# A change to a kernel

A Trainium2 kernel in raw Bass. Each change is traced through the code before it is run; then its result is given, and at the end why.

## The inputs

From the reference program:

~~~python
kernel_name = 'mk_macaron_d1_jaxref_r8_b9f0d4'
~~~

The reference program's inputs, by name, type and shape:

~~~text
L0_attn_x: float32 [4, 512, 128]
L0_attn_Wq: float32 [128, 128]
L0_attn_Wv: float32 [128, 128]
L0_attn_Wo: float32 [128, 128]
L0_attn_Wg: float32 [128, 128]
L0_attn_beta: float32 [16]
L0_attn_ln_gamma: float32 [128]
L0_attn_ln_beta: float32 [128]
L0_ffn_w_router: float32 [128, 8]
L0_ffn_w1: float32 [8, 128, 512]
L0_ffn_b1: float32 [8, 512]
L0_ffn_w2: float32 [8, 512, 128]
L0_ffn_b2: float32 [8, 128]
~~~

## The kernel

This version passes the check below. Parts that the changes do not touch are left out, as marked.

~~~python
from contextlib import ExitStack
import concourse.bass as bass
from concourse import mybir
ALU = mybir.AluOpType
ACT = mybir.ActivationFunctionType
AX_X = mybir.AxisListType.X
F32 = mybir.dt.float32
F16 = mybir.dt.float16
I32 = mybir.dt.int32
I16 = mybir.dt.int16
P = 128
H = 128
T = 2048
NT = T // P
SEQ = 512
NG = T // SEQ
TG = SEQ // P
E = 8
F = 512
# ... lines 20 to 26 stand in the diff
EPS = 1e-5
ROUND = 1.5 * 2.0 ** 23
# ... lines 29 to 41 stand in the diff
        def bank(name):
            return ctx.enter_context(nc.psum_tensor(name, [P, 512], F32))
        def sem(name):
            return ctx.enter_context(nc.semaphore(name))
        def sems(name, n):
# ... lines 47 to 55 stand in the diff
        W1 = sb("W1", [P, E, W1C])
        W2 = sb("W2", [P, E, FC * H])
        B2 = sb("B2", [P, E, H])
        AW = sb("AW", [P, A_END])
        CST = sb("CST", [P, C_END])
        HALF = sb("HALF", [P, D_END], F16)
# ... lines 62 to 67 stand in the diff
        rstd = sb("rstd", [P, NT])
        std = sb("std", [P, NT])
        neg_half = sb("neg_half", [P, TG])
        nmr = sb("nmr", [P, NT])
        nmean = sb("nmean", [P, NT])
        router = sb("router", [P, E])
# ... lines 74 to 82 left out
        hot = sb("hot", [P, E, NR], F16)
        run = sb("run", [P, E, NR], F16)
        full = sb("full", [P, NR, E])
        opened = sb("opened", [P, NT, E])
        shift = sb("shift", [P, NT, E])
        fresh = sb("fresh", [P, NT, E])
# ... lines 89 to 106 stand in the diff
        past = sb("past", [P, NT * E])
        past_n = sb("past_n", [P, 1])
        expert_of_tile = sb("expert_of_tile", [P, 1], I32)
# ... lines 110 to 115 left out
        decay_t = sb("decay_t", [P, 1])
        decay = sb("decay", [P, 1])
        decay_row = sb("decay_row", [P, SEQ])
# ... lines 119 to 121 left out
        sq = sb("sq", [P, 2, SEQ])
        dg = sb("dg", [P, 2, SEQ])
# ... lines 124 to 129 stand in the diff
        psH = [bank("psH0"), bank("psH1")]
        psY = bank("psY")
        psD, psV, psQ, psG = bank("psD"), bank("psV"), bank("psQ"), bank("psG")
# ... lines 133 to 149 stand in the diff
        pow_sb, rw_ps, rw_sb = sem("pow_sb"), sem("rw_ps"), sem("rw_sb")
        logit_ps = sem("logit_ps")
        zs_sb, ez_sb, run_sb, rank_ps = sems("zs_sb", 2), sems("ez_sb", 2), sems("run_sb", 2), sems("rank_ps", 2)
        exp_sb, hot_sb, row_ps, row_sb = sems("exp_sb", 2), sems("hot_sb", 2), sems("row_ps", 2), sems("row_sb", 2)
        xn_out = sems("xn_out", 2)
        w1_sb = sems("w1_sb", 2)
        xg_in = sems("xg_in", NJ)
# ... lines 157 to 160 left out
        add_sb, out_st = sem("add_sb"), sem("out_st")
        dt_sb, wo_sb, wr_ps = sem("dt_sb"), sem("wo_sb"), sem("wr_ps")
        v_ps, q_ps, g_ps, scan_sb, yq_sb = sem("v_ps"), sem("q_ps"), sem("g_ps"), sem("scan_sb"), sem("yq_sb")
        d_ps, gate_sb, sq_sb, dg_sb = sem("d_ps"), sem("gate_sb"), sem("sq_sb"), sem("dg_sb")
        std_sb = sem("std_sb")
        r_ps, r_sb, beta_ps, beta_sb = sem("r_ps"), sem("r_sb"), sem("beta_ps"), sem("beta_sb")
        vy_ps, vy_sb, ry_sb, o_ps = sem("vy_ps"), sem("vy_sb"), sem("ry_sb"), sem("o_ps")
        s_free, x2_sb = sem("s_free"), sem("x2_sb")
# ... lines 169 to 215 stand in the diff
                if n == 1:
                    nc.gpsimd.tensor_tensor(std[:, c], vare[:, c], rstd[:, c], ALU.mult).then_inc(std_sb, 1)
            def rsqrt_y(b):
                pool.wait_ge(vy_sb, b + 1)
                nc.gpsimd.tensor_tensor(rstd_y[:, b % 2, :], vary[:, b % 2, :], neg_half[:, :],
                                        ALU.pow).then_inc(ry_sb, 1)
            def gather(k):
                pool.wait_ge(row_sb[k], 1)
                pool.wait_ge(xn_out[k], 16 * NG)
                for j in range(NJ):
# ... lines 226 to 270 stand in the diff
                                                bias=nmr[:, t:t + 1])
                if part[-1] == TG - 1:
                    last.then_inc(xn1_sb if n == 1 else xn_sb[n // 2], 1)
# ... lines 274 to 279 left out
            def silu_gate(b):
                act.wait_ge(g_ps, b + 1)
                if b >= 2:
                    act.wait_ge(dg_sb, b - 1)
                    act.wait_ge(o_ps, b - 1)
                nc.scalar.activation(gate[:, b % 2, :], psG[:, :], ACT.Silu).then_inc(gate_sb, 1)
# ... lines 286 to 305 stand in the diff
            for b in range(NG):
                square(b)
                if b + 1 < NG:
                    silu_gate(b + 1)
# ... lines 310 to 318 stand in the diff
        @block.tensor
        def _(pe):
            def keep_warm(n, bank_):
                for _ in range(n):
                    nc.tensor.matmul(bank_[:, :], idle[:, 0:P], idle[:, :], start=True, stop=True)
            def turn_x(source, g, bank_, sem_):
                for i in range(TG):
# ... lines 326 to 351 stand in the diff
                    pe.wait_ge(xg_sb[k], j)
                nc.tensor.transpose(psT[:, 0:P], xg[:, j, :], ident).then_inc(xg_ps[k], 1)
            def up(k, j):
                pe.wait_ge(w1_sb[k], j + 1)
                pe.wait_ge(xg_sb[k], j + 1)
                if j >= 2:
                    pe.wait_ge(h_sb[k], (j - 1) * FC)
                for c in range(FC):
                    last = nc.tensor.matmul(psH[j % 2][:, c * P:(c + 1) * P], w1c[:, j % RING, c * P:(c + 1) * P],
                                            xgt[:, j % HRING, :], start=True, stop=True)
                last.then_inc(h_ps[k], 1)
            def down(k, j):
# ... lines 364 to 366 left out
                for c in range(FC):
                    pe.wait_ge(h_sb[k], j * FC + (c + 1))
                    last = nc.tensor.matmul(psY[:, 0:H], hid[:, j % 2, c * P:(c + 1) * P],
                                            W2[:, bass.ds(e, 1), c * H:(c + 1) * H].rearrange("p e n -> p (e n)"),
                                            start=(c == 0), stop=(c == FC - 1))
# ... lines 372 to 382 stand in the diff
                if j + 1 < NJ:
                    up(k, j + 1)
                if k == 0 and j == 0:
                    pe.wait_ge(w2_in, 16)
                down(k, j)
            def open_(b):
                pe.wait_ge(xn1_sb, b + 1)
# ... lines 390 to 403 stand in the diff
                    pe.wait_ge(sq_sb, b)
                    pe.wait_ge(dg_sb, b)
                nc.tensor.matmul(psD[:, :], CST[:, C_CENTER:C_CENTER + P], yq[:, b % 2, :],
                                 start=True, stop=True).then_inc(d_ps, 1)
            def route_part(b):
                if b:
                    pe.wait_ge(s_free, b)
                else:
                    pe.wait_ge(y_sb[0], NJ)
                for i in range(TG):
                    last = nc.tensor.matmul(psS[:, S_R + i * E:S_R + (i + 1) * E], XT[:, b, i * P:(i + 1) * P],
                                            router[:, :], start=True, stop=True)
                last.then_inc(r_ps, 1)
# ... lines 417 to 436 left out
            def out_gamma(b):
                pe.wait_ge(dg_sb, b + 1)
                if b:
                    pe.wait_ge(x2_sb, b)
                for i in range(TG - 1):
                    out_part(psC, i * HX, wo_gamma, dg, b, i)
                pe.wait_ge(vy_sb, b + 1)
# ... lines 444 to 483 stand in the diff
                tile(1, j)
        @block.vector
        def _(dve):
            steps = [0]
            def mark(ins):
                steps[0] += 1
                ins.then_inc(order, 1)
                return steps[0]
            def step(ins):
                dve.wait_ge(order, mark(ins))
            def over(ap, n):
                return ap.unsqueeze(2).broadcast_to([ap.shape[0], ap.shape[1], n])
# ... lines 496 to 505 stand in the diff
                    last = v.bn_aggr(mv[:, g * TG + i, :], bns[:, i, :])
                step(last)
                v.tensor_scalar(nmean[:, g * TG:(g + 1) * TG], mv[:, g * TG:(g + 1) * TG, 0], -1.0, None, ALU.mult)
                v.tensor_scalar(vare[:, g * TG:(g + 1) * TG], mv[:, g * TG:(g + 1) * TG, 1], EPS, None,
                                ALU.add).then_inc(var_sb[n], 1)
            def choose(got, t0, t1):
                c, n = slice(t0, t1), t1 - t0
                step(v.tensor_reduce(rmax[:, c], got, AX_X, ALU.max))
                step(v.tensor_tensor(z[:, c, :], got, over(rmax[:, c], E), ALU.subtract))
                step(v.scalar_tensor_tensor(key[:, c, :], z[:, c, :], 0.0, rows(CST[:, C_DEC:C_DEC + E], n),
                                            ALU.is_equal, ALU.mult))
# ... lines 517 to 525 stand in the diff
                dve.wait_ge(order, chosen)
# ... lines 527 to 534 stand in the diff
                now, before = full[:, 1:NR, :], full[:, 0:NT, :]
                flat = "p t e -> p (t e)"
                step(v.tensor_scalar(now, counts, 0.5 - 0.5 / P, ROUND, ALU.add, ALU.add))
# ... lines 538 to 583 stand in the diff
                step(v.tensor_scalar(half_w[:, :], prob[:, :], 0.5, None, ALU.mult))
# ... lines 585 to 600 stand in the diff
            def start_ffn(k):
# ... lines 602 to 613 stand in the diff
                if j + 3 < NJ:
                    fetch_w1(k, j + 3)
                finish(k, j)
            def combine(k, t):
# ... lines 618 to 643 stand in the diff
            def apply_gate(b):
                u = b % 2
                dve.wait_ge(gate_sb, b + 1)
                dve.wait_ge(d_ps, b + 1)
                dve.wait_ge(sq_sb, b + 1)
                v.tensor_tensor(dg[:, u, :], psD[:, :], gate[:, u, :], ALU.mult).then_inc(dg_sb, 1)
# ... lines 650 to 665 left out
            def add_gamma(b):
# ... lines 667 to 676 left out
                dve.wait_ge(order, last_tile)
# ... lines 678 to 735 stand in the diff
                    combined = mark(last)
                add_gamma(b)
                if b == 0:
                    dve.wait_ge(order, combined)
# ... lines 740 to 766 stand in the diff
    const[:, C_DEC:C_DEC + E] = E - np.arange(E)
# ... lines 768 to 783 stand in the diff
    }
    nc = bacc.Bacc("TRN2", target_bir_lowering=False, num_devices=1)
    args = [nc.dram_tensor(n, v.shape, mybir.dt.from_np(v.dtype), kind="ExternalInput").ap()
            for n, v in arrays.items()]
# ... lines 788 to 791 stand in the diff
~~~

## The check

Each version is built for the chip and then run in the instruction-level simulator with its race detector on. The run must end, and the outputs must be finite and agree with the reference within bounds. A version can fail by a data race, a semaphore race, a deadlock, NaN or inf, wrong values, a read of memory that it has not written, or a refusal by the build. The simulator fills memory that was never written with NaN and refuses most reads of bytes that still belong to an earlier tile.

## Change 1, to the kernel above

~~~diff
--- before.py
+++ after.py
@@ -20,7 +20,7 @@
 FC = F // P
 NJ = NT + E - 1
 READY = [t + E for t in range(NT)]
-RING = 4
+RING = 6
 HRING = 4
 W1C = F + FC
 HX = H + E
@@ -29,13 +29,15 @@
 NR = NT + 1
 C_ID, C_CENTER, C_DEC, C_LANE, C_ONE = 0, 128, 256, 264, 265
 C_TURN = 266
-C_END = C_TURN + NT * E
-D_TRI, D_SHARE, D_MASK, D_TOK = 0, 128, 256, 256 + E * NR
+C_ROUTER = C_TURN + NT * E
+C_EPS = C_ROUTER + E
+C_END = C_EPS + 1
+D_TRI, D_SHARE, D_ONES, D_MASK, D_TOK = 0, 128, 256, 384, 384 + E * NR
 D_END = D_TOK + NT
 S_BETA, S_GAMMA, S_R, S_VAR = 0, HX, 2 * HX, 2 * HX + TG * E
-A_Q, A_V, A_G, A_O, A_OT, A_GAMMA, A_BETA, A_DECAY, A_ROUTER = 0, 128, 256, 384, 512, 640, 641, 642, 643
-A_END = A_ROUTER + E
-def program(nc, x, w1, b2, w2, attn, const, half, out):
+A_Q, A_V, A_G, A_O, A_OT, A_GAMMA, A_BETA, A_DECAY = 0, 128, 256, 384, 512, 640, 641, 642
+A_END = A_DECAY + 1
+def program(nc, x, xt, w1, b2, w2, attn, const, half, out):
     with ExitStack() as ctx:
         def sb(name, shape, dt=F32):
             return ctx.enter_context(nc.sbuf_tensor(name, shape, dt))
@@ -47,9 +49,9 @@
             return [sem(f"{name}{i}") for i in range(n)]
         xn_dram = [nc.dram_tensor(f"xn_rows{k}", [T, H], F32, kind="Internal").ap() for k in range(2)]
         y_dram = [nc.dram_tensor(f"y_rows{k}", [NJ * P, H], F32, kind="Internal").ap() for k in range(2)]
-        xn_rows = [d.rearrange("(t p) h -> p t h", p=P) for d in xn_dram]
-        x_rows = x.rearrange("(t p) h -> p t h", p=P)
-        out_rows = out.rearrange("(t p) h -> p t h", p=P)
+        xn_rows = [d.rearrange("(p t) h -> p t h", p=P) for d in xn_dram]
+        x_rows = x.rearrange("(p t) h -> p t h", p=P)
+        out_rows = out.rearrange("(p t) h -> p t h", p=P)
         X = sb("X", [P, NT, HX])
         XN = sb("XN", [P, NT, H])
         XT = sb("XT", [P, NG, SEQ])
@@ -62,6 +64,7 @@
         ident = CST[:, C_ID:C_ID + P]
         tri = HALF[:, D_TRI:D_TRI + P]
         share = HALF[:, D_SHARE:D_SHARE + P]
+        ones = HALF[:, D_ONES:D_ONES + P]
         bns = sb("bns", [P, TG, 6])
         mv = sb("mv", [P, NT, 2])
         vare = sb("vare", [P, NT])
@@ -89,18 +92,17 @@
         newer = sb("newer", [P, E, NR])
         older = sb("older", [P, E, NR])
         limit = sb("limit", [P, E, NT])
-        jump = sb("jump", [P, E, NT])
         late = sb("late", [P, E, NT])
         moved = sb("moved", [P, E, NT])
         place = sb("place", [P, E, NT])
-        slot = sb("slot", [P, NT])
         slot_row = sb("slot_row", [P, NT], I32)
         slot_i = sb("slot_i", [P, NT], I16)
         lane_i = sb("lane_i", [P, NT], I16)
         tile_i = sb("tile_i", [P, NT], I16)
         idle = sb("idle", [P, 512], F16)
-        iota_h = sb("iota_h", [P, P, NT], I16)
-        lane_oh = sb("lane_oh", [P, P, NT], F16)
+        iota_lane = sb("iota_lane", [P, P, TG], I16)
+        iota_tile = sb("iota_tile", [P, NJ, NT], I16)
+        lane_oh = sb("lane_oh", [P, NG, P, TG], F16)
         tile_oh = sb("tile_oh", [P, NJ, NT], F16)
         tile_tok = sb("tile_tok", [P, NJ, NT], F16)
         row_of_slot = sb("row_of_slot", [P, NJ], I32)
@@ -124,6 +126,7 @@
         wo_gamma = sb("wo_gamma", [P, HX])
         wo_beta = sb("wo_beta", [P, HX])
         act_probe = sb("act_probe", [P, 1])
+        sums = sb("sums", [P, 2, TG])
         vary = sb("vary", [P, 2, TG])
         rstd_y = sb("rstd_y", [P, 2, TG])
         psT = bank("psT")
@@ -133,17 +136,16 @@
         psB, psC, psS = psH[0], psH[1], psY
         def turn_bank(b):
             return psT if b else psD
-        def first_turn_bank(g):
-            return (psT, psH[0], psH[1], psY)[g]
         def logit_bank(g):
-            return (psD, psV, psQ, psG)[g]
+            return (psD, psQ)[g // 2]
         psRank, psRow = psV, psG
-        x_in = sems("x_in", NG)
+        x_in, xt_in = sems("x_in", 2), sems("xt_in", 2)
         w1_in, b2_in = sem("w1_in"), sem("b2_in")
         w2_in, aw_in, cst_in, half_in = sem("w2_in"), sem("aw_in"), sem("cst_in"), sem("half_in")
         order = sem("order")
-        iota_sb, nh_set, idle_sb, hot_set = sem("iota_sb"), sem("nh_set"), sem("idle_sb"), sem("hot_set")
+        iota_sb, nh_set, idle_sb = sem("iota_sb"), sem("nh_set"), sem("idle_sb")
         var_sb, rstd_sb = sems("var_sb", 3), sems("rstd_sb", 3)
+        sum_sb = sem("sum_sb")
         xn_sb = sems("xn_sb", 2)
         xn1_sb = sem("xn1_sb")
         xt_ps, xt_sb = sems("xt_ps", 3), sems("xt_sb", 3)
@@ -169,47 +171,53 @@
         block = ctx.enter_context(nc.Block())
         @block.sync
         def _(sp):
-            def load_x(g):
-                sp.dma_start(X[:, g * TG:(g + 1) * TG, 0:H], x_rows[:, g * TG:(g + 1) * TG, :]).then_inc(x_in[g], 16)
-            def store_xn(k, g):
-                sp.wait_ge(xn_sb[k], g + 1)
-                sp.dma_start(xn_rows[k][:, g * TG:(g + 1) * TG, :],
-                             XN[:, g * TG:(g + 1) * TG, :]).then_inc(xn_out[k], 16)
+            def load_xt(u):
+                sp.dma_start(XT[:, 2 * u:2 * u + 2, :].rearrange("p g n -> p (g n)"),
+                             xt[:, 2 * u * SEQ:(2 * u + 2) * SEQ]).then_inc(xt_in[u], 16)
+            def load_x(u):
+                c = slice(2 * u * TG, (2 * u + 2) * TG)
+                sp.dma_start(X[:, c, 0:H], x_rows[:, c, :]).then_inc(x_in[u], 16)
+            def store_xn(g):
+                sp.wait_ge(xn_sb[1], g + 1)
+                sp.dma_start(xn_rows[1][:, g * TG:(g + 1) * TG, :],
+                             XN[:, g * TG:(g + 1) * TG, :]).then_inc(xn_out[1], 16)
             def store_y(k, j):
                 sp.wait_ge(y_sb[k], j + 1)
                 sp.dma_start(y_dram[k][j * P:(j + 1) * P, :], ys[:, j, :]).then_inc(y_out[j], 16)
-            def store_out(n, t0, t1):
-                sp.wait_ge(add_sb, n)
+            def store_out(t0, t1):
+                sp.wait_ge(add_sb, t1)
                 sp.dma_start(out_rows[:, t0:t1, :], X[:, t0:t1, 0:H]).then_inc(out_st, 16)
-            load_x(0)
             sp.dma_start(CST[:, :], const).then_inc(cst_in, 16)
-            for g in range(1, NG):
-                load_x(g)
-            sp.dma_start(AW[:, :], attn).then_inc(aw_in, 16)
+            for u in range(2):
+                load_xt(u)
             sp.dma_start(HALF[:, :], half).then_inc(half_in, 16)
-            sp.dma_start(W1[:, :, :].rearrange("p e n -> p (e n)"), w1).then_inc(w1_in, 16)
-            for g in range(NG):
-                store_xn(0, g)
-            sp.dma_start(W2[:, :, :].rearrange("p e n -> p (e n)"), w2).then_inc(w2_in, 16)
+            for u in range(2):
+                load_x(u)
+            sp.dma_start(W1[:, :, :], w1.rearrange("e p n -> p e n")).then_inc(w1_in, 16)
+            sp.dma_start(W2[:, :, :], w2.rearrange("e p n -> p e n")).then_inc(w2_in, 16)
             sp.dma_start(B2[:, :, :].rearrange("p e n -> p (e n)"), b2.partition_broadcast(P)).then_inc(b2_in, 16)
             for j in range(NJ):
                 store_y(0, j)
             for g in range(NG):
-                store_xn(1, g)
+                store_xn(g)
             for j in range(NJ):
                 store_y(1, j)
-            for b in range(NG - 1):
-                store_out(b + 1, b * TG, (b + 1) * TG)
-            store_out(NG, (NG - 1) * TG, NT - 1)
-            store_out(NG + 1, NT - 1, NT)
-            sp.wait_ge(out_st, 16 * (NG + 1))
+                if j == 20:
+                    store_out(0, 4)
+            store_out(4, 8)
+            store_out(8, NT - 1)
+            store_out(NT - 1, NT)
+            sp.wait_ge(out_st, 16 * NG)
         @block.gpsimd
         def _(pool):
             pows = [0]
             def rsqrt_x(n, g):
                 pows[0] += 1
                 c = slice(g * TG, (g + 1) * TG)
-                pool.wait_ge(var_sb[n], g + 1)
+                if n != 1 and g == NG - 1:
+                    pool.wait_ge(sum_sb, 4 * (n // 2) + 4)
+                else:
+                    pool.wait_ge(var_sb[n], g + 1)
                 nc.gpsimd.tensor_tensor(rstd[:, c], vare[:, c], neg_half[:, :], ALU.pow).then_inc(pow_sb, 1)
                 pool.wait_ge(pow_sb, pows[0])
                 nc.gpsimd.tensor_tensor(nmr[:, c], nmean[:, c], rstd[:, c], ALU.mult).then_inc(rstd_sb[n], 1)
@@ -226,45 +234,66 @@
                     pool.indirect_dma_start(out=xg[:, j, :], out_offset=None, in_=xn_dram[k],
                                             in_offset=bass.IndirectOffsetOnAxis(ap=row_of_slot[:, j:j + 1], axis=0)
                                             ).then_inc(xg_in[j], 16)
-            def gather_back(k, b):
-                for t in range(b * TG, (b + 1) * TG):
+            def gather_back(k, t0, t1):
+                for t in range(t0, t1):
                     for j in range(READY[t - 1] if t else 0, READY[t]):
                         pool.wait_ge(y_out[j], 16 * (k + 1))
                     pool.indirect_dma_start(out=yg[:, t, :], out_offset=None, in_=y_dram[k][0:READY[t] * P, :],
                                             in_offset=bass.IndirectOffsetOnAxis(ap=slot_row[:, t:t + 1], axis=0)
                                             ).then_inc(yg_in[t], 16)
             nc.gpsimd.memset(neg_half[:, :], -0.5).then_inc(nh_set, 1)
-            nc.gpsimd.iota(iota_h[:, :, :], [[1, P], [0, NT]], channel_multiplier=0).then_inc(iota_sb, 1)
+            nc.gpsimd.iota(iota_tile[:, :, :], [[1, NJ], [0, NT]], channel_multiplier=0)
+            nc.gpsimd.iota(iota_lane[:, :, :], [[1, P], [0, TG]], channel_multiplier=0).then_inc(iota_sb, 1)
             pool.wait_ge(nh_set, 1)
-            for g in range(NG):
+            for g in (0, 1, 3, 2):
                 rsqrt_x(0, g)
             gather(0)
-            gather_back(0, 0)
-            gather_back(0, 1)
+            gather_back(0, 0, 9)
             rsqrt_x(1, 0)
-            gather_back(0, 2)
+            gather_back(0, 9, 13)
             rsqrt_x(1, 1)
-            gather_back(0, 3)
+            gather_back(0, 13, 15)
             rsqrt_x(1, 2)
+            gather_back(0, 15, NT)
             rsqrt_y(0)
             rsqrt_x(1, 3)
             for b in range(NG - 1):
+                rsqrt_y(b + 1)
                 rsqrt_x(2, b)
-                rsqrt_y(b + 1)
             rsqrt_x(2, NG - 1)
             gather(1)
-            for b in range(NG):
-                gather_back(1, b)
+            gather_back(1, 0, NT)
         @block.scalar
         def _(act):
+            def store_xn(g):
+                act.wait_ge(xn_sb[0], (1, 2, 4, 3)[g])
+                act.dma_start(xn_rows[0][:, g * TG:(g + 1) * TG, :],
+                              XN[:, g * TG:(g + 1) * TG, :]).then_inc(xn_out[0], 16)
             def evacuate(n, g, bank_):
                 act.wait_ge(xt_ps[n], g + 1)
                 nc.scalar.copy(XT[:, g, :], bank_[:, :]).then_inc(xt_sb[n], 1)
+            def last_stats(k):
+                c = slice((NG - 1) * TG, NT)
+                for i in range(TG):
+                    last = nc.scalar.activation(sq[:, 0, i * H:(i + 1) * H], X[:, (NG - 1) * TG + i, 0:H], ACT.Identity,
+                                                accum_out=sums[:, 0, i:i + 1])
+                last.then_inc(sum_sb, 1)
+                act.wait_ge(sum_sb, 4 * k + 1)
+                nc.scalar.activation(nmean[:, c], sums[:, 0, :], ACT.Copy, scale=-1.0 / H).then_inc(sum_sb, 1)
+                act.wait_ge(sum_sb, 4 * k + 2)
+                for i in range(TG):
+                    t = (NG - 1) * TG + i
+                    last = nc.scalar.activation(sq[:, 1, i * H:(i + 1) * H], X[:, t, 0:H], ACT.Square,
+                                                bias=nmean[:, t:t + 1], accum_out=sums[:, 1, i:i + 1])
+                last.then_inc(sum_sb, 1)
+                act.wait_ge(sum_sb, 4 * k + 3)
+                nc.scalar.activation(vare[:, c], sums[:, 1, :], ACT.Identity, scale=1.0 / H,
+                                     bias=CST[:, C_EPS:C_EPS + 1]).then_inc(sum_sb, 1)
             def softmax_exp(k):
                 act.wait_ge(zs_sb[k], 1)
                 nc.scalar.activation(ez[:, :, :], zs[:, :, :], ACT.Exp).then_inc(ez_sb[k], 1)
             def normalise(n, g, part=range(TG)):
-                act.wait_ge(rstd_sb[n], g + 1)
+                act.wait_ge(rstd_sb[n], (1, 2, 4, 3)[g] if n == 0 else g + 1)
                 for i in part:
                     t = g * TG + i
                     last = nc.scalar.activation(XN[:, t, :], X[:, t, 0:H], ACT.Identity, scale=rstd[:, t:t + 1],
@@ -286,20 +315,27 @@
             def square(b):
                 act.wait_ge(d_ps, b + 1)
                 nc.scalar.activation(sq[:, b % 2, :], psD[:, :], ACT.Square).then_inc(sq_sb, 1)
-            act.wait_ge(aw_in, 16)
-            nc.scalar.activation(decay_t[:, :], AW[:, A_DECAY:A_DECAY + 1], ACT.Tanh, scale=0.5).then_inc(dt_sb, 1)
-            for g in range(NG):
-                evacuate(0, g, first_turn_bank(g))
+            act.wait_ge(cst_in, 16)
+            act.wait_ge(x_in[1], 16)
+            last_stats(0)
+            for g in (0, 1, 3, 2):
                 normalise(0, g)
+                store_xn(g)
+            act.dma_start(AW[:, :], attn).then_inc(aw_in, 16)
             softmax_exp(0)
-            nc.scalar.activation(act_probe[:, :], AW[:, A_DECAY:A_DECAY + 1], ACT.Silu)
+            nc.scalar.activation(act_probe[:, :], CST[:, C_ONE:C_ONE + 1], ACT.Silu)
             for j in range(NJ):
                 hidden(0, j)
+                if j == 3:
+                    act.wait_ge(aw_in, 16)
+                    nc.scalar.activation(decay_t[:, :], AW[:, A_DECAY:A_DECAY + 1], ACT.Tanh,
+                                         scale=0.5).then_inc(dt_sb, 1)
+                if j == 19:
+                    normalise(1, 0, (0, 1))
                 if j == 20:
-                    normalise(1, 0, (0, 1))
+                    normalise(1, 0, (2, 3))
                 if j == 21:
-                    normalise(1, 0, (2, 3))
-            evacuate(1, 0, turn_bank(0))
+                    evacuate(1, 0, turn_bank(0))
             normalise(1, 1)
             silu_gate(0)
             evacuate(1, 1, turn_bank(1))
@@ -310,9 +346,14 @@
                 if b + 2 < NG:
                     normalise(1, b + 2)
                     evacuate(1, b + 2, turn_bank(b + 2))
-                if b:
-                    normalise(2, b - 1)
-            normalise(2, NG - 1)
+                if b == 2:
+                    normalise(2, 0)
+            normalise(2, 1)
+            normalise(2, 2)
+            act.wait_ge(x2_sb, NG)
+            act.wait_ge(s_free, NG)
+            last_stats(1)
+            normalise(2, 3)
             softmax_exp(1)
             for j in range(NJ):
                 hidden(1, j)
@@ -326,26 +367,28 @@
                     last = nc.tensor.transpose(bank_[:, i * P:(i + 1) * P], source[:, g * TG + i, 0:H], ident)
                 last.then_inc(sem_, 1)
             def route(g):
-                pe.wait_ge(xt_sb[0], g + 1)
+                pe.wait_ge(xt_in[g // 2], 16)
                 for i in range(TG):
-                    last = nc.tensor.matmul(logit_bank(g)[:, i * E:(i + 1) * E], XT[:, g, i * P:(i + 1) * P],
+                    col = (g % 2 * TG + i) * E
+                    last = nc.tensor.matmul(logit_bank(g)[:, col:col + E], XT[:, g, i * P:(i + 1) * P],
                                             router[:, :], start=True, stop=True)
                 last.then_inc(logit_ps, 1)
             def slot_table(k):
                 pe.wait_ge(run_sb[k], 1)
                 ranks = psRank[:, 0:E * NT].rearrange("p (e t) -> p e t", e=E)
-                nc.tensor.matmul(ranks, share, run[:, :, 0:NT], start=True, stop=False)
+                nc.tensor.matmul(ranks, ones, run[:, :, 0:NT], start=True, stop=False)
                 nc.tensor.matmul(ranks, tri, hot[:, :, 1:NR], start=False, stop=True)
                 nc.tensor.matmul(psRank[:, E * NT:2 * E * NT].rearrange("p (t e) -> p t e", t=NT), share,
                                  run[:, :, 1:NR].rearrange("p e t -> p t e"), start=True, stop=True
                                  ).then_inc(rank_ps[k], 1)
-                keep_warm(8, psH[0])
-                pe.wait_ge(hot_sb[k], 1)
+                keep_warm(28, psH[0])
                 for t in range(NT):
-                    last = nc.tensor.matmul(psRow[:, 0:NJ], lane_oh[:, :, t], tile_tok[:, :, t],
+                    if t % TG == 0:
+                        pe.wait_ge(hot_sb[k], 2 + t // TG)
+                    last = nc.tensor.matmul(psRow[:, 0:NJ], lane_oh[:, t // TG, :, t % TG], tile_tok[:, :, t],
                                             start=(t == 0), stop=(t == NT - 1))
                 last.then_inc(row_ps[k], 1)
-                keep_warm(14, psH[0])
+                keep_warm(12, psH[0])
             def turn(k, j):
                 pe.wait_ge(xg_in[j], 16 * (k + 1))
                 if j:
@@ -372,11 +415,11 @@
                 last.then_inc(y_ps[k], 1)
             def start_ffn(k):
                 pe.wait_ge(exp_sb[k], 1)
-                if k == 0:
-                    pe.wait_ge(wo_sb, 1)
                 turn(k, 0)
+                keep_warm(2, psV)
+                up(k, 0)
                 turn(k, 1)
-                up(k, 0)
+                keep_warm(2, psV)
             def tile(k, j):
                 if j + 2 < NJ:
                     turn(k, j + 2)
@@ -390,14 +433,18 @@
                 if b > 1:
                     pe.wait_ge(xt_sb[1], b)
                 turn_x(XN, b, turn_bank(b), xt_ps[1])
-            def project(b):
+            def project(b, bank_, col, sem_, free):
                 pe.wait_ge(xt_sb[1], b + 1)
-                for bank_, col, sem_, free in ((psV, A_V, v_ps, scan_sb), (psQ, A_Q, q_ps, yq_sb),
-                                               (psG, A_G, g_ps, gate_sb)):
-                    if b:
-                        pe.wait_ge(free, b)
-                    nc.tensor.matmul(bank_[:, :], AW[:, col:col + H], XT[:, b, :],
-                                     start=True, stop=True).then_inc(sem_, 1)
+                if b:
+                    pe.wait_ge(free, b)
+                nc.tensor.matmul(bank_[:, :], AW[:, col:col + H], XT[:, b, :],
+                                 start=True, stop=True).then_inc(sem_, 1)
+            def project_v(b):
+                project(b, psV, A_V, v_ps, scan_sb)
+            def project_q(b):
+                project(b, psQ, A_Q, q_ps, yq_sb)
+            def project_g(b):
+                project(b, psG, A_G, g_ps, gate_sb)
             def centre(b):
                 pe.wait_ge(yq_sb, b + 1)
                 if b:
@@ -444,40 +491,48 @@
                 out_part(psS, S_BETA, wo_beta, gate, b, TG - 1)
                 out_part(psS, S_GAMMA, wo_gamma, dg, b, TG - 1).then_inc(o_ps, 1)
             pe.wait_ge(idle_sb, 1)
-            keep_warm(8, psT)
+            keep_warm(6, psT)
             pe.wait_ge(cst_in, 16)
-            for g in range(2):
-                pe.wait_ge(x_in[g], 16)
-                turn_x(X, g, first_turn_bank(g), xt_ps[0])
-            pe.wait_ge(aw_in, 16)
-            nc.tensor.matmul(psG[:, 0:E], CST[:, C_CENTER:C_CENTER + P], AW[:, A_ROUTER:A_ROUTER + E],
+            nc.tensor.matmul(psG[:, 0:E], CST[:, C_CENTER:C_CENTER + P], CST[:, C_ROUTER:C_ROUTER + E],
                              start=True, stop=True).then_inc(rw_ps, 1)
+            keep_warm(2, psT)
             pe.wait_ge(rw_sb, 1)
             for g in range(NG):
                 route(g)
-                if g + 2 < NG:
-                    pe.wait_ge(x_in[g + 2], 16)
-                    turn_x(X, g + 2, first_turn_bank(g + 2), xt_ps[0])
-            nc.tensor.matmul(psT[:, 0:E], AW[:, A_OT:A_OT + H], router[:, :], start=True, stop=True).then_inc(wr_ps, 1)
+            keep_warm(4, psT)
             pe.wait_ge(half_in, 16)
             slot_table(0)
             start_ffn(0)
             for j in range(NJ):
                 tile(0, j)
-                if j == 21:
+                if j == 4:
+                    pe.wait_ge(aw_in, 16)
+                    nc.tensor.matmul(psQ[:, 0:E], AW[:, A_OT:A_OT + H], router[:, :],
+                                     start=True, stop=True).then_inc(wr_ps, 1)
+                if j == 20:
                     open_(0)
-            project(0)
+            project_v(0)
+            project_q(0)
+            project_g(0)
+            centre(0)
             open_(1)
+            route_part(0)
+            project_v(1)
             for b in range(NG):
-                centre(b)
+                if b:
+                    centre(b)
+                    if b + 1 < NG:
+                        project_v(b + 1)
+                    route_part(b)
                 if b + 1 < NG:
-                    project(b + 1)
-                route_part(b)
+                    project_q(b + 1)
+                    project_g(b + 1)
                 out_beta(b)
                 token_variance(b)
                 out_gamma(b)
                 if b + 2 < NG:
                     open_(b + 2)
+            keep_warm(12, psD)
             slot_table(1)
             start_ffn(1)
             for j in range(NJ):
@@ -496,10 +551,12 @@
             def rows(ap, n):
                 return ap.unsqueeze(1).broadcast_to([ap.shape[0], n, ap.shape[1]])
             v = nc.vector
-            def ln_stats(n, g):
+            def ln_sums(g):
                 for i in range(TG):
                     last = v.bn_stats(bns[:, i, :], X[:, g * TG + i, 0:H])
-                step(last)
+                return mark(last)
+            def ln_stats(n, g):
+                dve.wait_ge(order, ln_sums(g))
                 ln_aggr(n, g)
             def ln_aggr(n, g):
                 for i in range(TG):
@@ -517,9 +574,10 @@
                 step(v.tensor_reduce(kmax[:, c], key[:, c, :], AX_X, ALU.max))
                 return mark(v.tensor_tensor(hot[:, :, 1 + t0:1 + t1].rearrange("p e t -> p t e"),
                                             key[:, c, :], over(kmax[:, c], E), ALU.is_equal))
-            def choose_first(g):
-                dve.wait_ge(logit_ps, g + 1)
-                return choose(logit_bank(g)[:, 0:TG * E].rearrange("p (t e) -> p t e", e=E), g * TG, (g + 1) * TG)
+            def choose_first(h):
+                dve.wait_ge(logit_ps, 2 * h + 2)
+                n = 2 * TG
+                return choose(logit_bank(2 * h)[:, 0:n * E].rearrange("p (t e) -> p t e", e=E), h * n, (h + 1) * n)
             def choose_second(b0, b1):
                 return choose(X[:, b0 * TG:b1 * TG, H:HX], b0 * TG, b1 * TG)
             def routing(k, chosen):
@@ -527,8 +585,9 @@
                 v.tensor_tensor_scan(run[:, :, :].rearrange("p e t -> p (e t)"), HALF[:, D_MASK:D_MASK + E * NR],
                                      hot[:, :, :].rearrange("p e t -> p (e t)"), 0.0, ALU.mult, ALU.add
                                      ).then_inc(run_sb[k], 1)
-                if k == 1:
-                    ln_stats(2, NG - 1)
+                if k == 0:
+                    dve.wait_ge(x_in[1], 16)
+                    ln_stats(0, 2)
                 dve.wait_ge(rank_ps[k], 1)
                 ranks = psRank[:, 0:E * NT].rearrange("p (e t) -> p e t", e=E)
                 counts = psRank[:, E * NT:2 * E * NT].rearrange("p (t e) -> p t e", t=NT)
@@ -538,46 +597,45 @@
                 summed = mark(v.tensor_tensor_scan(opened[:, :, :].rearrange(flat), now.rearrange(flat),
                                                    before.rearrange(flat), 0.0, ALU.add, ALU.subtract))
                 v.tensor_tensor(fresh[:, :, :], now, before, ALU.is_gt)
-                v.tensor_scalar(limit[:, :, :].rearrange("p e t -> p t e"), before, ROUND, None, ALU.subtract)
+                v.tensor_scalar(limit[:, :, :].rearrange("p e t -> p t e"), before, ROUND, float(P), ALU.subtract, ALU.mult)
                 dve.wait_ge(order, summed)
+                shifted = mark(v.scalar_tensor_tensor(shift[:, :, :], opened[:, :, :], ROUND, now, ALU.add, ALU.subtract))
+                beyond = mark(v.tensor_tensor(late[:, :, :], ranks, limit[:, :, :], ALU.is_ge))
+                dve.wait_ge(order, shifted)
+                latest = mark(v.scalar_tensor_tensor(newer[:, :, 1:NR].rearrange("p e t -> p t e"), fresh[:, :, :], float(P),
+                                                     shift[:, :, :], ALU.mult, ALU.mult))
+                dve.wait_ge(order, beyond)
+                v.scalar_tensor_tensor(moved[:, :, :], late[:, :, :], float(P),
+                                       shift[:, :, :].rearrange("p t e -> p e t"), ALU.mult, ALU.mult)
+                dve.wait_ge(order, latest)
+                step(v.tensor_tensor_scan(older[:, :, :].rearrange("p e t -> p (e t)"), HALF[:, D_MASK:D_MASK + E * NR],
+                                          newer[:, :, :].rearrange("p e t -> p (e t)"), 0.0, ALU.mult, ALU.max))
+                step(v.tensor_tensor(moved[:, :, :], moved[:, :, :], older[:, :, 0:NT], ALU.max))
+                step(v.tensor_tensor(place[:, :, :], ranks, moved[:, :, :], ALU.add))
+                step(v.tensor_tensor(place[:, :, :], place[:, :, :], hot[:, :, 1:NR], ALU.mult))
+                step(v.tensor_reduce(slot_i[:, :], place[:, :, :].rearrange("p e t -> p t e"), AX_X, ALU.add))
+                v.tensor_scalar(tile_i[:, :], slot_i[:, :], 7, None, ALU.logical_shift_right)
+                step(v.tensor_scalar(lane_i[:, :], slot_i[:, :], P - 1, None, ALU.bitwise_and))
+                tiled = mark(v.tensor_tensor(tile_oh[:, :, :], iota_tile[:, :, :], rows(tile_i[:, :], NJ), ALU.is_equal))
+                dve.wait_ge(order, tiled)
+                v.tensor_tensor(tile_tok[:, :, :], tile_oh[:, :, :], rows(HALF[:, D_TOK:D_TOK + NT], NJ),
+                                ALU.mult).then_inc(hot_sb[k], 1)
+                for i in range(NG):
+                    v.tensor_tensor(lane_oh[:, i, :, :], iota_lane[:, :, :], rows(lane_i[:, i * TG:(i + 1) * TG], P),
+                                    ALU.is_equal).then_inc(hot_sb[k], 1)
                 counted = mark(v.scalar_tensor_tensor(past[:, :], opened[:, :, :].rearrange(flat),
                                                       CST[:, C_LANE:C_LANE + 1], CST[:, C_TURN:C_TURN + NT * E],
                                                       ALU.is_le, ALU.mult))
-                step(v.scalar_tensor_tensor(shift[:, :, :], opened[:, :, :], ROUND, now, ALU.add, ALU.subtract))
-                latest = mark(v.tensor_tensor(newer[:, :, 1:NR].rearrange("p e t -> p t e"), fresh[:, :, :],
-                                              shift[:, :, :], ALU.mult))
+                v.tensor_copy(slot_row[:, :], slot_i[:, :])
                 dve.wait_ge(order, counted)
                 counted = mark(v.tensor_reduce(past_n[:, :], past[:, :], AX_X, ALU.add))
-                dve.wait_ge(order, latest)
-                older_ = mark(v.tensor_tensor_scan(older[:, :, :].rearrange("p e t -> p (e t)"),
-                                                   HALF[:, D_MASK:D_MASK + E * NR],
-                                                   newer[:, :, :].rearrange("p e t -> p (e t)"), 0.0,
-                                                   ALU.mult, ALU.max))
-                dve.wait_ge(order, counted)
-                v.tensor_copy(expert_of_tile[:, :], past_n[:, :]).then_inc(exp_sb[k], 1)
-                beyond = mark(v.tensor_tensor(late[:, :, :], ranks, limit[:, :, :], ALU.is_ge))
-                dve.wait_ge(order, older_)
-                step(v.tensor_tensor(jump[:, :, :], shift[:, :, :].rearrange("p t e -> p e t"), older[:, :, 0:NT],
-                                     ALU.subtract))
-                v.tensor_tensor(place[:, :, :], ranks, older[:, :, 0:NT], ALU.add)
-                dve.wait_ge(order, beyond)
-                step(v.tensor_tensor(moved[:, :, :], late[:, :, :], jump[:, :, :], ALU.mult))
-                step(v.tensor_tensor(place[:, :, :], place[:, :, :], moved[:, :, :], ALU.add))
-                step(v.tensor_tensor(place[:, :, :], place[:, :, :], hot[:, :, 1:NR], ALU.mult))
-                step(v.tensor_reduce(slot[:, :], place[:, :, :].rearrange("p e t -> p t e"), AX_X, ALU.add))
-                step(v.tensor_scalar(slot_i[:, :], slot[:, :], float(P), None, ALU.mult))
-                v.tensor_scalar(tile_i[:, :], slot_i[:, :], 7, None, ALU.logical_shift_right)
-                step(v.tensor_scalar(lane_i[:, :], slot_i[:, :], P - 1, None, ALU.bitwise_and))
-                tiled = mark(v.tensor_tensor(tile_oh[:, :, :], iota_h[:, 0:NJ, :], rows(tile_i[:, :], NJ), ALU.is_equal))
-                v.tensor_tensor(lane_oh[:, :, :], iota_h[:, :, :], rows(lane_i[:, :], P), ALU.is_equal)
-                dve.wait_ge(order, tiled)
-                v.tensor_tensor(tile_tok[:, :, :], tile_oh[:, :, :], rows(HALF[:, D_TOK:D_TOK + NT], NJ),
-                                ALU.mult).then_inc(hot_sb[k], 1)
-                v.tensor_scalar(slot_row[:, :], slot[:, :], float(P), None, ALU.mult)
                 dve.wait_ge(rstd_sb[2 * k], NG)
                 v.tensor_tensor(zs[:, :, :], z[:, :, :], over(rstd[:, :], E), ALU.mult).then_inc(zs_sb[k], 1)
                 dve.wait_ge(row_ps[k], 1)
                 v.tensor_copy(row_of_slot[:, :], psRow[:, 0:NJ]).then_inc(row_sb[k], 1)
+                dve.wait_ge(order, counted)
+                v.tensor_copy(expert_of_tile[:, :], past_n[:, :]).then_inc(exp_sb[k], 1)
+            def weigh(k):
                 dve.wait_ge(ez_sb[k], 1)
                 step(v.tensor_reduce(ssum[:, :], ez[:, :, :], AX_X, ALU.add))
                 step(v.reciprocal(prob[:, :], ssum[:, :]))
@@ -585,16 +643,16 @@
             def fetch_x(k, j):
                 dve.wait_ge(xg_ps[k], j + 1)
                 v.tensor_copy(xgt[:, j % HRING, :], psT[:, 0:P]).then_inc(xg_sb[k], 1)
-            def expert(j):
-                return bass.ds(dve.value_load(expert_of_tile[j:j + 1, 0:1], min_val=0, max_val=E - 1), 1)
+            experts = {}
             def fetch_w1(k, j):
-                e = expert(j)
+                e = bass.ds(dve.value_load(expert_of_tile[j:j + 1, 0:1], min_val=0, max_val=E - 1), 1)
+                experts[j] = e
                 if j >= RING:
                     dve.wait_ge(h_ps[k], j - RING + 1)
                     dve.wait_ge(h_sb[k], (j - RING + 1) * FC)
                 v.tensor_copy(w1c[:, j % RING, :], W1[:, e, :].rearrange("p e n -> p (e n)")).then_inc(w1_sb[k], 1)
             def finish(k, j):
-                e = expert(j)
+                e = experts.pop(j)
                 dve.wait_ge(y_ps[k], j + 1)
                 v.tensor_tensor(ys[:, j, :], psY[:, 0:H], B2[:, e, :].rearrange("p e n -> p (e n)"),
                                 ALU.add).then_inc(y_sb[k], 1)
@@ -602,12 +660,14 @@
                 dve.wait_ge(exp_sb[k], 1)
                 if k == 0:
                     dve.wait_ge(w1_in, 16)
-                for j in range(3):
-                    fetch_w1(k, j)
+                fetch_w1(k, 0)
+                weigh(k)
+                fetch_w1(k, 1)
+                fetch_x(k, 0)
+                fetch_w1(k, 2)
+                fetch_x(k, 1)
                 if k == 0:
                     dve.wait_ge(b2_in, 16)
-                fetch_x(k, 0)
-                fetch_x(k, 1)
             def tile(k, j):
                 if j + 2 < NJ:
                     fetch_x(k, j + 2)
@@ -618,26 +678,21 @@
                 dve.wait_ge(yg_in[t], 16 * (k + 1))
                 return v.scalar_tensor_tensor(X[:, t, 0:H], yg[:, t, :], half_w[:, t:t + 1], X[:, t, 0:H],
                                               ALU.mult, ALU.add)
-            def combine_stats(b, part=range(TG)):
-                for i in part:
-                    last = combine(0, b * TG + i)
-                step(last)
-                for i in part:
-                    last = v.bn_stats(bns[:, i, :], X[:, b * TG + i, 0:H])
-                if part[-1] == TG - 1:
+            def combine_stats(t):
+                step(combine(0, t))
+                last = v.bn_stats(bns[:, t % TG, :], X[:, t, 0:H])
+                if t % TG == TG - 1:
                     step(last)
-                    ln_aggr(1, b)
-            def combine_out(b):
-                for i in range(TG):
-                    last = combine(1, b * TG + i)
-                    if b * TG + i == NT - 2:
-                        last.then_inc(add_sb, 1)
-                last.then_inc(add_sb, 1)
-            def attend(b):
+                    ln_aggr(1, t // TG)
+            def combine_out(t):
+                combine(1, t).then_inc(add_sb, 1)
+            def scan(b):
                 u = b % 2
                 dve.wait_ge(v_ps, b + 1)
                 v.tensor_tensor_scan(state[:, u, :], decay_row[:, :], psV[:, :], 0.0,
                                      ALU.mult, ALU.add).then_inc(scan_sb, 1)
+            def times_q(b):
+                u = b % 2
                 dve.wait_ge(scan_sb, b + 1)
                 dve.wait_ge(q_ps, b + 1)
                 v.tensor_tensor(yq[:, u, :], psQ[:, :], state[:, u, :], ALU.mult).then_inc(yq_sb, 1)
@@ -678,58 +733,67 @@
                 add(TG - 1, psS[:, S_GAMMA:S_GAMMA + HX]).then_inc(s_free, 1)
                 add(1, psC[:, HX:2 * HX])
                 add(2, psC[:, 2 * HX:3 * HX]).then_inc(x2_sb, 1)
-            def row_stats(b):
+            def row_sums(b):
                 dve.wait_ge(x2_sb, b + 1)
                 dve.wait_ge(s_free, b + 1)
-                ln_stats(2, b)
+                return ln_sums(b)
             v.memset(idle[:, :], 0.0).then_inc(idle_sb, 1)
             v.memset(hot[:, :, 0:1], 0.0)
             v.memset(newer[:, :, 0:1], 0.0)
             v.memset(full[:, 0:1, :], ROUND)
+            dve.wait_ge(rw_ps, 1)
+            v.tensor_copy(router[:, :], psG[:, 0:E]).then_inc(rw_sb, 1)
             dve.wait_ge(x_in[0], 16)
             ln_stats(0, 0)
-            dve.wait_ge(x_in[1], 16)
+            dve.wait_ge(cst_in, 16)
+            choose_first(0)
             ln_stats(0, 1)
-            dve.wait_ge(rw_ps, 1)
-            v.tensor_copy(router[:, :], psG[:, 0:E]).then_inc(rw_sb, 1)
-            for g in range(2, NG):
-                dve.wait_ge(x_in[g], 16)
-                ln_stats(0, g)
+            chosen = choose_first(1)
             dve.wait_ge(half_in, 16)
-            for g in range(NG):
-                chosen = choose_first(g)
             dve.wait_ge(iota_sb, 1)
             routing(0, chosen)
-            dve.wait_ge(dt_sb, 1)
-            step(v.tensor_scalar(decay[:, :], decay_t[:, :], 0.5, 0.5, ALU.mult, ALU.add))
-            v.tensor_copy(decay_row[:, :], decay[:, 0:1].broadcast_to([P, SEQ]))
-            dve.wait_ge(wr_ps, 1)
-            for w, col in ((wo_gamma, A_GAMMA), (wo_beta, A_BETA)):
-                v.tensor_scalar(w[:, 0:H], AW[:, A_O:A_O + H], AW[:, col:col + 1], None, ALU.mult)
-                last = v.tensor_scalar(w[:, H:HX], psT[:, 0:E], AW[:, col:col + 1], None, ALU.mult)
-            last.then_inc(wo_sb, 1)
+            def prepare_decay():
+                dve.wait_ge(dt_sb, 1)
+                step(v.tensor_scalar(decay[:, :], decay_t[:, :], 0.5, 0.5, ALU.mult, ALU.add))
+                v.tensor_copy(decay_row[:, :], decay[:, 0:1].broadcast_to([P, SEQ]))
+            def prepare_wo():
+                dve.wait_ge(wr_ps, 1)
+                for w, col in ((wo_gamma, A_GAMMA), (wo_beta, A_BETA)):
+                    v.tensor_scalar(w[:, 0:H], AW[:, A_O:A_O + H], AW[:, col:col + 1], None, ALU.mult)
+                    last = v.tensor_scalar(w[:, H:HX], psQ[:, 0:E], AW[:, col:col + 1], None, ALU.mult)
+                last.then_inc(wo_sb, 1)
             start_ffn(0)
             for j in range(NJ):
                 tile(0, j)
-                if 16 <= j < 20:
-                    combine_stats(0, (j - 16,))
-                if j == 20:
-                    combine_stats(1, (0, 1))
+                if j == 5:
+                    prepare_decay()
+                if j == 7:
+                    prepare_wo()
+                if 13 <= j < 21:
+                    combine_stats(j - 13)
                 if j == 21:
-                    combine_stats(1, (2, 3))
-            attend(0)
-            combine_stats(2)
+                    combine_stats(8)
+                    combine_stats(9)
+            combine_stats(10)
+            scan(0)
+            times_q(0)
+            combine_stats(11)
             for b in range(NG):
                 apply_gate(b)
                 if b + 1 < NG:
-                    attend(b + 1)
+                    scan(b + 1)
                 own_logits(b)
+                if b + 1 < NG:
+                    times_q(b + 1)
                 if b:
-                    row_stats(b - 1)
-                if b + 1 == NG:
-                    choose_second(0, NG - 1)
+                    summed = row_sums(b - 1)
+                if b == 2:
+                    choose_second(0, 2)
                 var_y(b)
                 add_beta(b)
+                if b:
+                    dve.wait_ge(order, summed)
+                    ln_aggr(2, b - 1)
                 if b == 0:
                     for i in range(TG):
                         last = combine(0, (NG - 1) * TG + i)
@@ -740,27 +804,26 @@
                     ln_stats(1, NG - 1)
             dve.wait_ge(x2_sb, NG)
             dve.wait_ge(s_free, NG)
-            chosen = choose_second(NG - 1, NG)
+            chosen = choose_second(2, NG)
             routing(1, chosen)
             start_ffn(1)
             for j in range(NJ):
                 tile(1, j)
-            combine_out(0)
-            combine_out(1)
-            combine_out(2)
-            combine_out(3)
+                if j >= 16:
+                    combine_out(j - 16)
+            for t in range(7, NT):
+                combine_out(t)
 def kernel(**inputs):
     import numpy as np
     import concourse.bacc as bacc
     from concourse.bass_utils import run_bass_kernel_spmd
     a = {n: np.asarray(v) for n, v in inputs.items()}
-    w1 = a["L0_ffn_w1"].transpose(1, 0, 2)
-    b1 = a["L0_ffn_b1"].reshape(E, FC, P).transpose(2, 0, 1)
-    w2 = a["L0_ffn_w2"].reshape(E, FC, P, H).transpose(2, 0, 1, 3)
+    w1 = a["L0_ffn_w1"]
+    b1 = a["L0_ffn_b1"].reshape(E, FC, P).transpose(0, 2, 1)
+    w2 = a["L0_ffn_w2"].reshape(E, FC, P, H).transpose(0, 2, 1, 3)
     attn = np.concatenate([a["L0_attn_Wq"].T, a["L0_attn_Wv"].T, a["L0_attn_Wg"].T, a["L0_attn_Wo"].T, a["L0_attn_Wo"],
                            a["L0_attn_ln_gamma"][:, None], a["L0_attn_ln_beta"][:, None],
-                           np.repeat(a["L0_attn_beta"], H // a["L0_attn_beta"].shape[0])[:, None],
-                           a["L0_ffn_w_router"]], axis=1)
+                           np.repeat(a["L0_attn_beta"], H // a["L0_attn_beta"].shape[0])[:, None]], axis=1)
     const = np.zeros((P, C_END), np.float32)
     const[:, C_ID:C_ID + P] = np.eye(P)
     const[:, C_CENTER:C_CENTER + P] = np.eye(P) - 1.0 / H
@@ -768,16 +831,20 @@
     const[:, C_LANE] = np.arange(P)
     const[:, C_ONE] = 1.0
     const[:, C_TURN:C_TURN + NT * E] = np.where(np.arange(NT * E) % E == E - 1, 1 - E, 1)
+    const[:, C_ROUTER:C_ROUTER + E] = a["L0_ffn_w_router"]
+    const[:, C_EPS] = EPS
     half = np.zeros((P, D_END), np.float16)
-    half[:, D_TRI:D_TRI + P] = np.triu(np.ones((P, P)), 1) / P
+    half[:, D_TRI:D_TRI + P] = np.triu(np.ones((P, P)), 1)
     half[:, D_SHARE:D_SHARE + P] = 1.0 / P
+    half[:, D_ONES:D_ONES + P] = 1.0
     half[:, D_MASK:D_MASK + E * NR] = np.tile(np.arange(NR) > 0, E)
-    half[:, D_TOK:D_TOK + NT] = np.arange(P)[:, None] + P * np.arange(NT)
+    half[:, D_TOK:D_TOK + NT] = NT * np.arange(P)[:, None] + np.arange(NT)
     arrays = {
-        "x": np.ascontiguousarray(a["L0_attn_x"].reshape(T, H)),
-        "w1": np.ascontiguousarray(np.concatenate([w1, b1], axis=2).reshape(P, E * W1C)),
+        "x": np.ascontiguousarray(a["L0_attn_x"].reshape(NT, P, H).transpose(1, 0, 2).reshape(T, H)),
+        "xt": np.ascontiguousarray(a["L0_attn_x"].reshape(T, H).T),
+        "w1": np.ascontiguousarray(np.concatenate([w1, b1], axis=2)),
         "b2": np.ascontiguousarray(a["L0_ffn_b2"].reshape(E * H)),
-        "w2": np.ascontiguousarray(w2.reshape(P, E * F)),
+        "w2": np.ascontiguousarray(w2.reshape(E, P, F)),
         "attn": np.ascontiguousarray(attn),
         "const": const,
         "half": half,
@@ -788,4 +855,4 @@
     out = nc.dram_tensor("out", (T, H), F32, kind="ExternalOutput").ap()
     program(nc, *args, out)
     r = run_bass_kernel_spmd(nc, [arrays], core_ids=[0])
-    return r.results[0]["out"].reshape(a["L0_attn_x"].shape)
+    return r.results[0]["out"].reshape(P, NT, H).transpose(1, 0, 2).reshape(a["L0_attn_x"].shape)
~~~

### Trace

1. Hunks in diff order.
 - Constants: RING 4→6; the router and eps move into CST; D_ONES is added to HALF.
 - DRAM rows are now "(p t)". `jump`, `slot` and `iota_h` go; `iota_lane`, `iota_tile`, the 4-D `lane_oh` and `sums` come.
 - Banks: logits sit in psD/psQ. Semaphores: x_in and xt_in have two each, sum_sb is new.
 - SP: XT is loaded directly, xn stores for k=0 move to the scalar queue, and output is stored in four parts.
 - Pool: group order is 0,1,3,2, with new gather_back spans.
 - ACT: last_stats, store_xn, AW load, moved normalise calls.
 - PE: `ones` for ranks, hot_sb per group, split project, wr matmul into psQ at j=4.
 - DVE: routing is reordered, slot_i is reduced directly, weigh and prepare_* move, ln_sums is split, combine is per tile.
 - Host: x, xt, w1, w2, half and out are laid out again.

2. Layouts. Host x row p*16+t holds token t*128+p, and `(p t) h -> p t h` gives X[p,t] that token. XT column (4g+i)*128+p is the same token. D_TOK is `NT * p + t`, at most 2047, exact in fp16, and equals the new xn row. Output reverses the transpose. w1 is [E,P,516] and w2 is [E,P,512], matching their tiles. This closes.

3. Group order 0,1,3,2. Pool increments rstd_sb[0] to 1,2,3,4 for groups 0,1,3,2; normalise waits `(1, 2, 4, 3)[g]`, so group 3 waits 3 and group 2 waits 4. xn_sb[0] follows the same tuple. var_sb[0] reaches 3 with ln_stats(0,2), which rsqrt_x(0,2) waits for. Group 3 waits sum_sb≥4, and n=2 waits 8. Counts agree.

4. last_stats. CST is awaited before C_EPS and x_in[1] before X[12:16]. Each use of sums, nmean and vare is separated by a sum_sb wait. In pass 1, sq could still be read by PE; `act.wait_ge(s_free, NG)` follows add_gamma(3), which follows o_ps. The earlier Pool reader of vare for std increments std_sb, whose wait is in omitted lines, and that point is left unjudged here.

5. XT and banks. Route waits xt_in. evacuate(1,g) follows PE transposes issued after all routes. keep_warm on psV follows exp_sb, now the final increment of routing, so the ranks have been read. keep_warm(12, psD) follows the dg_sb≥4 wait in out_gamma(3); the matching sq_sb wait would be in omitted lines.

6. psQ at j=4. Can project_q(0) overwrite it before prepare_wo reads it? DVE issues prepare_wo after tile 7, and PE needs later w1_sb/xg_sb increments to reach j=20. The DVE queue is strict FIFO, so the read and the wo writes precede. AW: PE waits aw_in, and DVE follows through wr_ps. dt_sb comes at ACT j=3 and is needed at DVE j=5. Closed.

7. Deadlock at the seam. ACT finishes hidden(0,20), then normalises tiles 2,3 of group 0. PE opens group 0 after tile 20, which has already issued up(21), so hidden(0,21) can run and evacuate(1,0) follows. rsqrt_x(1,0) needs combine_stats(3), at DVE j=16; gathers of t=0..8 need y tiles 0..15. Tile 9 is gathered after that, needing y up to 16, and is consumed at j=21. rsqrt_x(1,1) needs t=7, at j=20. Later, scan(0) needs v_ps=1, and PE gives it without DVE's combine_stats(11). At b=2, normalise(2,0) needs ln_aggr(2,0), issued in DVE's b=1. No cycle appears.

8. Output. add_sb counts tiles. store_out(0,4) needs 4, reached at DVE j=19, before y_sb[1] gives SP its j=20. Four stores make 64 = 16*NG.

9. Slot table. hot_sb is 1 after tile_tok and 2..5 after lane groups; PE waits `2 + t // TG`. lane_oh[:, i] is [P,128,4], matching iota_lane and the broadcast lane_i. iota_tile is [P,23,16]. One increment on the second iota covers both, since each Q7 core does the first before the second.

10. Arithmetic in routing. ranks is now a token count, limit is `(before - ROUND) * P`, and shift is multiplied by P in newer and moved. A hot token that is late lies in a fresh tile, and shift there is not below older because other experts' openings only grow; max therefore selects correctly. place is at most 23*128-1 = 2943, which fits int16. The reduce writes `slot_i` (I16) directly from fp32. Whether the builder objects to an integer output for add is not settled by the code, and the Trainium skill does not say.

11. DVE's own ordering in the reordered block, in issue order:
 (a) `summed = mark(... opened ...)`
 (b) fresh, unmarked
 (c) `v.tensor_scalar(limit..., ALU.subtract, ALU.mult)`, unmarked
 (d) `dve.wait_ge(order, summed)`
 (e) `shifted = mark(...)`
 (f) `beyond = mark(v.tensor_tensor(late, ranks, limit, ALU.is_ge))`.
 Is the write of limit complete before (f) reads it? The wait at (d) reaches only (a), issued two instructions before (c). (e) is marked, but its wait, `dve.wait_ge(order, shifted)`, stands after (f). Nothing between (c) and (f) waits on anything at or after (c).

12. Did the old order cover it? There, a step on shift (issued after limit) and waits for counted and latest came before the late instruction, so limit's completion was implied. The move took late ahead of all of them. Does FIFO issue replace the wait? The Trainium skill's VectorE page says the DRAIN does not make a same-engine read-after-write safe. It reports that one intervening op removes the stale read on silicon, and (e) is one, but that measurement is not a semaphore order. The kernel's own discipline waits across intervening ops, for example `dve.wait_ge(order, summed)` with fresh and limit in between.

13. Remaining pairs. latest reads fresh after the shifted wait. moved reads late after beyond. older reads newer after latest. The max reads moved, issued before the stepped scan. tile_i precedes the stepped lane_i, and tile_oh has its wait. past_n waits counted, and so does expert_of_tile. ln_aggr(2,b-1) waits the marked bn_stats. Only limit is uncovered.

14. RING=6: slot reuse waits `j - RING + 1` in h_ps and the matching h_sb; w1c adds 4128 bytes, partly paid by removed buffers. The experts dict holds about four live registers.

15. Weighing. The unordered write and read of limit exist on every schedule, already in routing(0), and a race detector that tracks completion by semaphores should report them. The int16 reduce is a lesser build risk. If the detector accepts an intervening op as order, the rest appears consistent. The forecast is a data race on `limit`.

Verdict before the run: it fails with a data race (chance of passing: 27 in 100).

### Result

The version was refused by the build.

~~~text
ValueError: Not accumulating in float32! This might be a precision bug. Fix or silence `with nc.allow_low_precision(reason=...):`
  line 856, in kernel: program(nc, *args, out)
  line 540, in program: @block.vector
  line 754, in _: routing(0, chosen)
  line 616, in routing: step(v.tensor_reduce(slot_i[:, :], place[:, :, :].rearrange("p e t -> p t e"), AX_X, ALU.add))
~~~

## Trying a fix

The build refuses the `tensor_reduce` with `ALU.add` in `routing(0, chosen)`, because its output is not float32. The change removed the F32 tile `slot` and sent the sum straight into `slot_i`, which is I16; step 10 left open whether the builder allows this. A repair has to sum into float32 and convert afterwards. A restored `slot` followed by a `tensor_copy` does this, and `slot_row` can still be copied from `slot_i`. The other printed add reduction that the change moves writes `past_n`, which is F32. Step 11 also shows `limit` written without a mark and read by `beyond` after a wait that reaches only `summed`. The refusal comes before any run and would hide that race, so the write of `limit` becomes a `step`.

~~~diff
--- before.py
+++ after.py
@@ -96,4 +96,5 @@
         moved = sb("moved", [P, E, NT])
         place = sb("place", [P, E, NT])
+        slot = sb("slot", [P, NT])
         slot_row = sb("slot_row", [P, NT], I32)
         slot_i = sb("slot_i", [P, NT], I16)
@@ -598,5 +599,6 @@
                                                    before.rearrange(flat), 0.0, ALU.add, ALU.subtract))
                 v.tensor_tensor(fresh[:, :, :], now, before, ALU.is_gt)
-                v.tensor_scalar(limit[:, :, :].rearrange("p e t -> p t e"), before, ROUND, float(P), ALU.subtract, ALU.mult)
+                step(v.tensor_scalar(limit[:, :, :].rearrange("p e t -> p t e"), before, ROUND, float(P),
+                                     ALU.subtract, ALU.mult))
                 dve.wait_ge(order, summed)
                 shifted = mark(v.scalar_tensor_tensor(shift[:, :, :], opened[:, :, :], ROUND, now, ALU.add, ALU.subtract))
@@ -614,5 +616,6 @@
                 step(v.tensor_tensor(place[:, :, :], ranks, moved[:, :, :], ALU.add))
                 step(v.tensor_tensor(place[:, :, :], place[:, :, :], hot[:, :, 1:NR], ALU.mult))
-                step(v.tensor_reduce(slot_i[:, :], place[:, :, :].rearrange("p e t -> p t e"), AX_X, ALU.add))
+                step(v.tensor_reduce(slot[:, :], place[:, :, :].rearrange("p e t -> p t e"), AX_X, ALU.add))
+                step(v.tensor_copy(slot_i[:, :], slot[:, :]))
                 v.tensor_scalar(tile_i[:, :], slot_i[:, :], 7, None, ALU.logical_shift_right)
                 step(v.tensor_scalar(lane_i[:, :], slot_i[:, :], P - 1, None, ALU.bitwise_and))
~~~

The reduction now ends in float32, and the copy converts whole numbers up to 2943, so it loses nothing. Both new steps count through `mark`, so later `order` waits stay consistent. `slot` adds 64 bytes per partition. The `limit` read is now ordered. What remains is a fault elsewhere in this wide change, likely in a semaphore order or a bank reuse that rests on left-out lines. The traced counts agree, so a pass is somewhat more likely than not. Chance of passing: 66 in 100.

The patched version passed the check.

The pass confirms that a float32 sum with a separate conversion gets through the build, and so cures the fault; the patched version was not run on a chip. It gives up the direct sum into `slot_i`. It does not prove the order on `limit` was needed, and that step holds `shifted` back. "The other printed add reduction" is false: `ssum` is another, moved into `weigh`, its declaration left out. "A repair has to sum into float32 and convert afterwards" is false too: the message also offers `nc.allow_low_precision(reason=...)`.

## Why change 1 failed

The deciding rule comes from the builder's message: a `tensor_reduce` with `ALU.add` whose output is not float32 is refused, however small its values are, unless it is written under `nc.allow_low_precision(reason=...)`. Before the change a float32 output protected these lines, and a separate `tensor_scalar` scaled it into the I16 tile. The values were never the danger: `place` is multiplied by `hot`, so a token with a unique key maximum sums one slot number and seven zeros, which I16 holds.

On a chip. The build refuses this version, so no program exists and nothing reaches a chip.

The trace in hindsight. Step 10 stood on the faulting line and left it open, and step 15 then ranked it "a lesser build risk". The check's list of failures names a refusal by the build but not this rule, so the refusal could not be derived with certainty. The `I16` in the declaration, the `ALU.add` in the reduce and the removal of the F32 output were still the signs of it. A refusal by the build also comes before any race the simulator could report, so it should have been weighed first.

Steps 11 and 12 read the order of `limit` correctly: no wait covers its write before `beyond` reads it. The patched version waits on that write. The order without that wait never reached the simulator, so whether the detector would report it is not shown.

Step 9 is right that one increment on the second iota covers both. Its reason is complete once it is added that the instruction completes only when all cores have finished, which the step leaves unsaid.

To carry over. When a change gives an add-reduction a new output, for example by merging it with the cast that followed it, check the output dtype against the builder's low-precision rule and look for an `nc.allow_low_precision` around it. Settle a possible build refusal before any race found in the same block.
